# A change to a kernel

A Trainium2 kernel in raw Bass. Each change is traced through the code before it is run; then its result is given, and at the end why.

## The inputs

From the reference program:

~~~python
kernel_name = 'mk_decoder_preln_d1_seqx_r4_ad7e61'
~~~

The reference program's inputs, by name, type and shape:

~~~text
x: float32 [8, 256, 512]
ctx_2048: float32 [8, 256, 512]
L0_attn_Wq: float32 [512, 512]
L0_attn_bq: float32 [512]
L0_attn_Wk: float32 [512, 512]
L0_attn_bk: float32 [512]
L0_attn_Wv: float32 [512, 512]
L0_attn_bv: float32 [512]
L0_attn_Wo: float32 [512, 512]
L0_attn_bo: float32 [512]
L0_xattn_ssm_kernel: float32 [32, 512]
L0_xattn_D: float32 [32]
L0_ffn_Wr: float32 [512, 12]
L0_ffn_br: float32 [12]
L0_ffn_w1: float32 [12, 512, 1280]
L0_ffn_b1: float32 [12, 1280]
L0_ffn_w2: float32 [12, 1280, 512]
L0_ffn_b2: float32 [12, 512]
L0_ffn_Wp1: float32 [512, 256]
L0_ffn_bp1: float32 [256]
L0_ffn_Wp2: float32 [256, 1]
L0_ffn_bp2: float32 [1]
~~~

## The kernel

This version passes the check below. Parts that the changes do not touch are left out, as marked.

~~~python
from contextlib import ExitStack
import concourse.bass as bass
from concourse import mybir
F32 = mybir.dt.float32
F32R = mybir.dt.float32r
I32 = mybir.dt.int32
BF16 = mybir.dt.bfloat16
U32 = mybir.dt.uint32
ACT = mybir.ActivationFunctionType
ALU = mybir.AluOpType
AX_X = mybir.AxisListType.X
P = 128
B, S, D = 8, 256, 512
KD = D // P
TPB = S // P
NT = B * TPB
HEADS = 16
HD = D // HEADS
START, RECENT = 26, 64
NK = START + RECENT
SCALE = float(HD) ** -0.5
EPS = 1e-5
# ... lines 23 to 34 left out
GROUP = 4
# ... lines 36 to 44 left out
WS = KD * FF + KF * D
WC = 512
# ... lines 47 to 60 left out
HALVES = 2
BH = B // HALVES
C_GRP = C_TRASH + 1
NCONST = C_GRP + 2 * BH - 1
def view(ap, off, dims):
    return bass.AP(tensor=ap.tensor, offset=ap.offset + off, ap=[ap.ap[0]] + [list(d) for d in dims])
def bc(ap, n):
    return bass.AP(tensor=ap.tensor, offset=ap.offset, ap=[list(d) for d in ap.ap] + [[0, n]])
class Steps:
    def __init__(self, eng, sem, base=0):
        self.eng, self.sem, self.base, self.n = eng, sem, base, 0
    def do(self, ins):
        self.n += 1
        ins.then_inc(self.sem, 1)
        self.eng.wait_ge(self.sem, self.base + self.n)
def attention(nc, xs, cst, x, wqT, wkT, wvT, woT, bq, bk, bv, bo, consts, qe, taps, diag, kpad):
    with ExitStack() as ctx:
        def sb(name, shape, dt=F32):
            return ctx.enter_context(nc.sbuf_tensor(name, shape, dt))
        def psum(name, shape):
            return ctx.enter_context(nc.psum_tensor(name, shape, F32))
        def sem(name):
            return ctx.enter_context(nc.semaphore(name))
        whi = [sb(n, [P, KD * D], F32R) for n in ("wq_hi", "wk_hi", "wv_hi", "wo_hi")]
        wlo = [sb(n, [P, KD * D], F32R) for n in ("wq_lo", "wk_lo", "wv_lo", "wo_lo")]
# ... lines 86 to 94 stand in the diff
        qkb = sb("qkb", [P, 3, D])
        rc = sb("rc", [P, D])
        rs = sb("rs", [P, D])
        qT = sb("qT", [P, TPB, KD, P])
        kT = sb("kT", [P, KD, NK])
        vv = sb("vv", [NK, D])
        mx = sb("mx", [P, HEADS])
        nmx = sb("nmx", [P, TPB, HEADS])
        pm = sb("pm", [P, TPB, HEADS * NK])
        den = sb("den", [P, TPB, HEADS])
        rden = sb("rden", [P, TPB, HEADS])
        pT = sb("pT", [NK, HEADS * P])
        oh, ol = (sb(n, [P, KD, P], F32R) for n in ("oT_hi", "oT_lo"))
        yo = sb("yo", [P, D])
# ... lines 109 to 115 stand in the diff
        kp = pT[0:SH, 0:KPAD]
        bank = psum("bank", [P, 8, 512])
        ps_t = bank[:, 0]
# ... lines 119 to 127 stand in the diff
        w_rounded, w_split = sem("w_rounded_a"), sem("w_split")
        xh_ready, oh_ready = sem("xh_ready_a"), sem("oh_ready")
        xt_done = sem("xt_done")
        qkt_done = sem("qkt_done")
# ... lines 132 to 134 left out
        p_evac = sem("p_evac")
# ... lines 136 to 145 left out
        dve_step = sem("dve_step")
        pool_step = sem("pool_step")
        stats_done = sem("stats_done")
        aggr_done = sem("aggr_done")
# ... lines 150 to 152 left out
        rstd1_ready = sem("rstd1_ready")
        xn1_ready = sem("xn1_ready")
# ... lines 155 to 177 stand in the diff
        @block.sync
        def _(sp):
            xt = x.rearrange("b (t p) d -> p (b t) d", p=P)
            def load_x(i):
                part = slice(TPB * X_PARTS[i][0], TPB * X_PARTS[i][1])
                sp.dma_start(xs[:, part, :], xt[:, part, :]).then_inc(x_in[i], 16)
            def load_w(j, src, done):
                sp.dma_start(raw[j].rearrange("p (k n) -> p k n", k=KD),
                             src.rearrange("(k p) n -> p k n", p=P)).then_inc(done, 16)
            load_x(0)
            load_w(WQ_, wqT, wq_in)
# ... lines 189 to 197 stand in the diff
            sp.wait_ge(pad_ready, 1)
            sp.dma_start(kpad, kp).then_inc(pad_out, 16)
            sp.wait_ge(pad_out, 16)
        @block.scalar
# ... lines 202 to 208 stand in the diff
            def evac(done, n, dst, src):
                act.wait_ge(done, n)
                nc.scalar.activation(dst, src, ACT.Copy).then_inc(t_evac, 1)
            def round_w(j):
                act.wait_ge((wq_in, wk_in, wv_in, wo_in)[j], 16)
                for f in range(2):
                    part = slice(f * KD * D // 2, (f + 1) * KD * D // 2)
                    nc.scalar.activation(whi[j][:, part], raw[j][:, part], ACT.Copy)\
                        .then_inc(w_rounded, 1)
# ... lines 218 to 224 stand in the diff
                evac(qkt_done, 3 * b + t + 1, qT[:, t].rearrange("p k n -> p (k n)"), ps_t[:])
            def evac_k(b):
                evac(qkt_done, 3 * b + 3, kT[:], ps_t[:].rearrange("p (k n) -> p k n", k=KD)[:, :, 0:NK])
            def exps(b, t, halves=(0, 1), at=4):
                for f in halves:
                    act.wait_ge(nmx_ready, 4 * b + 2 * t + f + 1)
                    for s in range(8 * f, 8 * f + 8):
                        last = nc.scalar.activation(pm[:, t, s * NK:(s + 1) * NK],
                                                    bank[:, at + s // 4, (s % 4) * NK:(s % 4 + 1) * NK], ACT.Exp,
                                                    bias=nmx[:, t, s:s + 1], scale=SCALE,
                                                    accum_out=den[:, t, s:s + 1])
                    last.then_inc(exp_done, 1)
            def evac_pt(b, t):
                for f in range(2):
                    act.wait_ge(pt_done, 4 * b + 2 * t + f + 1)
                    nc.scalar.activation(view(pT[:], f * 8 * P, [[4 * P, 2], [1, 4 * P]]),
                                         ps_s[0:NK, 2 * f:2 * f + 2], ACT.Copy).then_inc(pt_evac, 1)
            def evac_n(b):
                act.wait_ge(nt_done, 2 * b + 1)
                nc.scalar.activation(q_tile(qe, b, 0), ps_tile(ps_t), ACT.Copy).then_inc(t_evac, 1)
# ... lines 245 to 266 stand in the diff
            round_w(WQ_)
# ... lines 268 to 284 stand in the diff
            evac_pt(b, 0)
            exps(b, 1, (1,), 0)
            evac_o(b, 0)
            evac_n(b - 1)
            evac_o(b, 1)
            evac_n(b)
        @block.gpsimd
        def _(pool):
            def rope(b, j, steps):
                idx = p_qkv(b, j)
                pool.wait_ge(p_evac, idx + 1)
                n = P if j < 2 else NK
                src = qkb[0:n, j]
# ... lines 298 to 306 left out
                steps.do(nc.gpsimd.tensor_tensor(full(rc[0:n]), full(src), cos, ALU.mult))
                nc.gpsimd.tensor_tensor(pair(out, 0), pair(rc[0:n], 0), pair(rs[0:n], 0), ALU.subtract)
                nc.gpsimd.tensor_tensor(pair(out, 1), pair(rc[0:n], 1), pair(rs[0:n], 1), ALU.add)\
                    .then_inc(roped, 1)
                pool.wait_ge(roped, roped_index(b, j) + 1)
            def roped_index(b, j):
# ... lines 313 to 375 stand in the diff
                    dve.wait_ge(w_rounded, 2 * j + f + 1)
                    nc.vector.tensor_tensor(wlo[j][:, part], raw[j][:, part], whi[j][:, part].bitcast(F32),
                                            ALU.subtract).then_inc(w_split, 1)
# ... lines 379 to 385 stand in the diff
            def low_o(b, t):
                dve.wait_ge(oh_ready, 2 * b + t + 1)
                nc.vector.tensor_tensor(ol[:], ps_o[:], oh[:].bitcast(F32), ALU.subtract).then_inc(o_evac, 1)
            def rope_first(j):
                dve.wait_ge(p_evac, j + 1)
                n = P if j < 2 else NK
                src, half_ = qkb[0:n, j], HD // 2
# ... lines 393 to 398 left out
                nc.vector.tensor_tensor(pair(rs[0:n], 0), pair(src, 1), sin, ALU.mult)
                nc.vector.tensor_tensor(pair(rs[0:n], 1), pair(src, 0), sin, ALU.mult)
                steps.do(nc.vector.tensor_tensor(full(rc[0:n]), full(src), cos, ALU.mult))
# ... lines 402 to 410 stand in the diff
                                            ALU.mult).then_inc(nmx_ready, 1)
            def softmax_sum(b, t, steps, halves=(0, 1)):
                for f in halves:
                    dve.wait_ge(exp_done, 4 * b + 2 * t + f + 1)
                    probs = view(half(pm, t, f), 0, [[NK, 8], [1, NK]])
# ... lines 416 to 428 stand in the diff
            def variance(b):
                dve.wait_ge(stats1_done, TPB * b + TPB)
                settle()
                for t in range(TPB):
                    nc.vector.bn_aggr(mv1[:, t], stats1[:, t]).then_inc(aggr1_done, 1)
                dve.wait_ge(aggr1_done, TPB * b + TPB)
                nc.vector.tensor_scalar(rstd1[:], mv1[:, :, 1], EPS, None, ALU.add).then_inc(var1_ready, 1)
            def normalise_1(b):
                dve.wait_ge(rstd1_ready, b + 1)
                if not isinstance(b, int) or b:
                    dve.wait_ge(nt_done, TPB * b)
                for t in range(TPB):
                    nc.vector.tensor_scalar(xn1[:, t], xs[:, TPB * b + t], mv1[:, t, 0:1], rstd1[:, t:t + 1],
                                            ALU.subtract, ALU.mult).then_inc(xn1_ready, 1)
# ... lines 443 to 487 stand in the diff
            low_x(0, 0)
# ... lines 489 to 521 stand in the diff
                if f == 0:
                    dve.wait_ge(pv_done, 2 * B - 1)
# ... lines 524 to 543 stand in the diff
        @block.tensor
        def _(pe):
            pe.wait_ge(c_in, 16)
            ident = cst[:, C_ID:C_ID + P]
# ... lines 548 to 571 stand in the diff
                        pe.wait_ge(w_split, 2 * j + k // 2 + 1)
                    part = slice(k * D, (k + 1) * D)
                    nc.tensor.matmul(out, hi[k], whi[j][:, part], start=(k == 0), stop=False)
                    nc.tensor.matmul(out, hi[k], wlo[j][:, part], start=False, stop=False)
                lo_wait()
# ... lines 577 to 596 stand in the diff
                    pe.wait_ge(t_evac, t_qk(b, 2) + 1)
                if free is None:
# ... lines 599 to 607 left out
            def p_t(b, t, f):
                pe.wait_ge(p_ready, 4 * b + 2 * t + f + 1)
                for h in range(8 * f, 8 * f + 8):
                    last = nc.tensor.transpose(ps_s[0:NK, h // 4, (h % 4) * P:(h % 4 + 1) * P],
                                               pm[:, t, h * NK:(h + 1) * NK], ident)
                last.then_inc(pt_done, 1)
            def p_v(b, t, last=False):
                if last and t:
                    pe.wait_ge(pt_evac_last, 2)
# ... lines 617 to 623 stand in the diff
                        head, at = 4 * k + g, (4 * g + k) * P
# ... lines 625 to 682 stand in the diff
            pe.wait_ge(exp_done, 4 * b + 3)
            p_v(b, 0)
            pe.wait_ge(pt_evac, 4 * b + 2)
# ... lines 686 to 697 stand in the diff
    with ExitStack() as ctx:
        def sb(name, shape, dt=F32):
            return ctx.enter_context(nc.sbuf_tensor(name, shape, dt))
        def sem(name):
            return ctx.enter_context(nc.semaphore(name))
# ... lines 703 to 709 left out
        stats = sb("stats_c", [P, NT, 6])
        mv = sb("mv_c", [P, NT, 2])
        rstd = sb("rstd_c", [P, NT])
        nmr = sb("nmr_c", [P, NT])
        power = sb("power_c", [P, 1])
        wr_sb = sb("wr_sb", [P, KD, HD])
        br_sb = sb("br_sb", [P, E])
        xn = sb("xn_c", [P, 2, D])
# ... lines 718 to 721 left out
        ps = ctx.enter_context(nc.psum_tensor("ps_b", [P, 8, 512], F32))
# ... lines 723 to 734 left out
        stats_done, aggr = sem("stats_done_c"), sem("aggr_c")
# ... lines 736 to 738 left out
        xt_done = sem("xt_done_c")
# ... lines 740 to 762 left out
        def _(sp):
# ... lines 764 to 774 left out
            def store(n):
                rows = slice(token_tile(n) * P, (token_tile(n) + 1) * P)
                sp.wait_ge(x2_ready, n + 1)
                sp.dma_start(x2d[rows], xs[:, token_tile(n)]).then_inc(x2_out, 16)
                sp.wait_ge(xn_ready, n + 1)
                sp.dma_start(xnd[rows], xn[:, n % 2]).then_inc(xn_out[n % 2], 16)
# ... lines 781 to 787 left out
            sp.dma_start(br_sb[:], br.partition_broadcast(P)).then_inc(small_in, 16)
# ... lines 789 to 804 left out
        def _(pool):
# ... lines 806 to 821 left out
            def inverse_std(n):
                pool.wait_ge(aggr, n + 1)
                r = rstd[:, n:n + 1]
                nc.gpsimd.tensor_scalar(r, mv[:, n, 1:2], EPS, None, ALU.add).then_inc(scaled, 1)
                pool.wait_ge(scaled, 2 * n + 1)
                nc.gpsimd.tensor_tensor(r, r, power[:], ALU.pow).then_inc(rstd_ready, 1)
                pool.wait_ge(rstd_ready, n + 1)
                m = nmr[:, n:n + 1]
                nc.gpsimd.tensor_tensor(m, mv[:, n, 0:1], r, ALU.mult).then_inc(scaled, 1)
# ... lines 831 to 848 left out
        def _(act):
# ... lines 850 to 868 left out
            def normalise(n):
                act.wait_ge(nmr_ready, n + 1)
                if n > 1:
                    act.wait_ge(xt_done, n - 1)
                    act.wait_ge(xn_out[n % 2], 16 * (n // 2))
                nc.scalar.activation(xn[:, n % 2], xs[:, token_tile(n)], ACT.Identity, bias=nmr[:, n:n + 1],
                                     scale=rstd[:, n:n + 1]).then_inc(xn_ready, 1)
            def evac_x(n):
                act.wait_ge(xt_done, n + 1)
                if n >= B:
                    act.wait_ge(lt_done, n // GROUP - 1)
                if n < IN_TURNED:
                    ins = nc.scalar.activation(split_row(xT[:, n % B]), gap_view(1), ACT.Copy)
                else:
                    ins = nc.scalar.activation(xT[:, n % B], ps[:, 2 + n % 2], ACT.Copy)
                ins.then_inc(xt_evac, 1)
                return ins
# ... lines 886 to 927 left out
        def _(pe):
# ... lines 929 to 950 left out
            def sum_t(n):
# ... lines 952 to 956 left out
                for l in range(LB):
                    at = (l * B + b) * S + t * P
                    last = nc.tensor.transpose(sums_slot(n, l), res[:, at:at + P], ident)
                last.then_inc(rt_done, 1)
            def x_t(n):
                pe.wait_ge(xn_ready, n + 1)
                free_banks(HALF + 7 + 2 * n if n < IN_TURNED else SH)
                if n > IN_TURNED + 1:
                    pe.wait_ge(xt_evac, n - 1)
                for k in range(KD):
                    last = nc.tensor.transpose(turned_slot(n, k), xn[:, n % 2, k * P:(k + 1) * P], ident)
                last.then_inc(xt_done, 1)
# ... lines 969 to 1016 left out
        def _(dve):
            v = nc.vector
            def contract(h):
# ... lines 1020 to 1034 left out
                v.tensor_reduce(view(res[:], h * CH, [[S, LB * B], [1, CH]]),
                                view(o, 0, [lb_o, [CH, CH], [1, CH]]), AX_X, ALU.add).then_inc(res_ready, 1)
# ... lines 1037 to 1049 left out
            def take_logits(g):
                dve.wait_ge(logit_done, g + 1)
                first = token_tile(GROUP * g)
# ... lines 1053 to 1075 left out
def route(nc, cst, prob, w_hi, w_lo, split_done, wcat, b2, b2_sb, b2_in, b2_ready, xnd, first, tabs):
    gidx, sidx, wt, eid, tstart_i, wexp = tabs
    gi, xg, gi_ready, g_in = first
    with ExitStack() as ctx:
        def sb(name, shape, dt=F32):
            return ctx.enter_context(nc.sbuf_tensor(name, shape, dt))
        def psum(name, shape):
            return ctx.enter_context(nc.psum_tensor(name, shape, F32))
        def sem(name):
            return ctx.enter_context(nc.semaphore(name))
# ... lines 1086 to 1102 left out
        PLACE, TILE = NT * P, NT * COLS
# ... lines 1104 to 1110 left out
        dve_step = sem("dve_step_r")
# ... lines 1112 to 1120 left out
        def value_hot(k):
            at = 2 * PLACE + (k % 2) * 2 * TILE
# ... lines 1123 to 1183 left out
        def _(dve):
            v = nc.vector
            steps = Steps(dve, dve_step)
# ... lines 1187 to 1294 left out
def experts(nc, cst, w_hi, w_lo, stage, stage_in, split_done, wcat, b2, b2_sb, b2_in, b2_ready, b1_sb, xnd, x2d, x2,
# ... lines 1296 to 1299 left out
    with ExitStack() as ctx:
        def sb(name, shape, dt=F32):
            return ctx.enter_context(nc.sbuf_tensor(name, shape, dt))
        def psum(name, shape):
            return ctx.enter_context(nc.psum_tensor(name, shape, F32))
        def sem(name):
            return ctx.enter_context(nc.semaphore(name))
# ... lines 1307 to 1319 left out
        ps_t = psum("ps_td", [P, 3, 512])
# ... lines 1321 to 1342 left out
        def _(sp):
            def load(e, slot):
                n = first_tile(sp, e - 1, 1)
                row = sp.snap(e * D) if not isinstance(e, int) else e * D
                for c in range(NCHUNK):
                    at = sp.snap(e * (P * WS) + c * WC)
# ... lines 1349 to 1362 left out
            for h in range(HALVES):
                part = slice(h * NT // HALVES, (h + 1) * NT // HALVES)
# ... lines 1365 to 1372 left out
        def _(dve):
            def split(e, c):
                n = e * NCHUNK + c
                at = (e % 2) * WS + c * WC
                hi, lo = (view(w[:], at, [[1, WC]]) for w in (w_hi, w_lo))
# ... lines 1378 to 1405 left out
        def _(pool):
# ... lines 1407 to 1409 left out
            def settle(k):
                nc.gpsimd.tensor_tensor(tick[:, k:k + 1], wt[:, 0:1], wt[:, 0:1], ALU.add)
# ... lines 1412 to 1467 left out
        def _(act):
# ... lines 1469 to 1471 left out
            def evac_x(i):
                act.wait_ge(x_done, i + 1)
                act.wait_ge(xl_ready, i + 1)
                nc.scalar.activation(xf[:], ps_x[:], ACT.Copy)
                nc.scalar.activation(xh[:], ps_x[:], ACT.Copy).then_inc(xh_ready, 1)
# ... lines 1477 to 1515 left out
        def _(pe):
# ... lines 1517 to 1521 left out
            def x_t(i, j, par):
                pe.wait_ge(g_in[par], 16 * j + 16)
                pe.wait_ge(xh_ready, i + 1)
                for k in range(KD):
                    last = nc.tensor.transpose(ps_x[:, k * P:(k + 1) * P], xg[:, par, k * P:(k + 1) * P], ident)
                last.then_inc(x_done, 1)
            def part(w, e, at, n):
# ... lines 1529 to 1581 left out
def finish(nc, cst, x2, x2_in, end, gate, out):
# ... lines 1583 to 1585 left out
    with ExitStack() as ctx:
        def sb(name, shape, dt=F32):
            return ctx.enter_context(nc.sbuf_tensor(name, shape, dt))
        def psum(name):
            return ctx.enter_context(nc.psum_tensor(name, [P, HALVES, 512], F32))
        def sem(name):
            return ctx.enter_context(nc.semaphore(name))
# ... lines 1593 to 1608 left out
        def _(sp):
            dst = out.rearrange("b (t p) d -> p (b t) d", p=P)
# ... lines 1611 to 1693 left out
        def sb(stack, name, shape, dt=F32):
            return stack.enter_context(nc.sbuf_tensor(name, shape, dt))
# ... lines 1696 to 1706 left out
                xs = sb(early, "xs", [P, NT, D])
# ... lines 1708 to 1792 left out
~~~

## The check

Each version is built for the chip and then run in the instruction-level simulator with its race detector on. The run must end, and the outputs must be finite and agree with the reference within bounds. A version can fail by a data race, a semaphore race, a deadlock, NaN or inf, wrong values, a read of memory that it has not written, or a refusal by the build. The simulator fills memory that was never written with NaN and refuses most reads of bytes that still belong to an earlier tile.

## Change 1, to the kernel above

~~~diff
--- before.py
+++ after.py
@@ -86,9 +86,9 @@
         raw = [qe[:, j * KD * D:(j + 1) * KD * D] for j in range(4)]
         WQ_, WK_, WV_, WO_ = range(4)
         bias_q, bias_k, bias_v, bias_o = (sb(n, [P, D]) for n in ("bias_q", "bias_k", "bias_v", "bias_o"))
-        stats = sb("stats", [P, NT, 6])
-        mv = sb("mv", [P, NT, 2])
-        rstd = sb("rstd", [P, NT])
+        stats = sb("stats", [P, TPB, 6])
+        mv = sb("mv", [P, TPB, 2])
+        rstd = sb("rstd", [P, TPB])
         xn = sb("xn", [P, TPB, D])
         xh, xl = (sb(n, [P, TPB, KD, P], F32R) for n in ("xT_hi", "xT_lo"))
         xkh, xkl = (sb(n, [P, KD, NK], F32R) for n in ("xkT_hi", "xkT_lo"))
@@ -109,7 +109,7 @@
         stats1 = sb("stats1", [P, TPB, 6])
         mv1 = sb("mv1", [P, TPB, 2])
         rstd1 = sb("rstd1", [P, TPB])
-        power = sb("power", [P, NT])
+        power = sb("power", [P, TPB])
         turn = sb("turn_a", [P, 1])
         xn1 = sb("xn1", [P, TPB, D])
         dd = sb("dd", [SH, 1])
@@ -119,9 +119,11 @@
         ps_o = bank[:, 1].rearrange("p (k n) -> p k n", k=KD)
         ps_p = bank[:, 2:4]
         ps_s = bank[:, 4:8]
-        X_PARTS = ((0, 1), (1, 2), (2, 4), (4, B))
+        X_PARTS = ((0, 1), (1, 2), (2, 3), (3, B))
+        X_LAST = len(X_PARTS) - 1
         x_in = [sem(f"x_in{i}") for i in range(len(X_PARTS))]
-        c_in, wq_in, wk_in, wv_in, wo_in, b_in = (sem(n) for n in ("c_in", "wq_in", "wk_in", "wv_in", "wo_in", "b_in"))
+        c_in, wq_in, wk_in, wv_in, wo_in = (sem(n) for n in ("c_in", "wq_in", "wk_in", "wv_in", "wo_in"))
+        b_in, bvo_in = sem("b_in"), sem("bvo_in")
         var_ready = sem("var_ready")
         std_ready = sem("std_ready")
         xn_ready = sem("xn_ready")
@@ -155,23 +157,45 @@
         nt_done = sem("nt_done")
         power_ready = sem("power_ready")
         taps_in, pad_zero, pad_ready, pad_out = (sem(n) for n in ("taps_in", "pad_zero", "pad_ready", "pad_out"))
+        def static(b, n):
+            return isinstance(b, int) and b < n
         def t_xt(b, t):
-            return (t, 5 + t)[b] if isinstance(b, int) and b < 2 else 7 * b - 4 + t
+            if static(b, 2):
+                return (t, 5 + t)[b]
+            return 7 * b - 4 if t == 0 else 7 * b - 3
         def t_qk(b, j):
-            if isinstance(b, int) and b < 2:
+            if static(b, 2):
                 return 5 * b + 2 + j
-            return 7 * b + (-1, 0, 2)[j]
+            return 7 * b + (-1, 1, 2)[j]
         def t_nt(b, t):
             if not isinstance(b, int) or b < B - 2:
-                return 7 * b + (12, 15)[t]
+                return 7 * b + (12, 14)[t]
             return 7 * B - 4 + 2 * (b - B + 2) + t
+        QKV_BANK, WO_BANK = (0, 1, 0, 1), (0, 1)
         def p_qkv(b, j):
-            return 4 + 6 * (b - 1) + (0, 1, 2, 4)[j] if not isinstance(b, int) or b else j
-        def p_wo(b, t, last):
-            return 4 + 6 * b + (t if last else (3, 5)[t])
-        bank_qkv0, bank_qkv, bank_wo, bank_wo_last = (0, 1, 0, 1), (0, 1, 0, 0), (1, 1), (0, 1)
+            if static(b, 1):
+                return j
+            return 6 * b + (-2, -1, 0, 2)[j]
+        def p_wo(b, t):
+            if static(b, B) and b == B - 1:
+                return 6 * b + 4 + t
+            return 6 * b + (7, 9)[t]
+        def p_before_qkv(b, j):
+            if static(b, 1):
+                return (None, None, 0, 1)[j]
+            if static(b, 2) and j == 0:
+                return p_qkv(0, 2)
+            if static(b, 2) and j == 1:
+                return p_qkv(0, 3)
+            return (p_wo(b - 2, 0), p_wo(b - 2, 1), p_qkv(b, 0), p_qkv(b, 1))[j]
+        def p_before_wo(b, t):
+            if static(b, B) and b == B - 1:
+                return p_wo(b - 1, t)
+            return p_qkv(b + 1, 2 + t)
         def key_part(t):
             return ((0, START, 0), (P - RECENT, P, START))[t]
+        def x_bank(b, t):
+            return bank[:, 4] if static(b, 1) and t == 1 else ps_t[:]
         def half(buf, t, f):
             return buf[:, t, f * 8 * NK:(f + 1) * 8 * NK]
         block = ctx.enter_context(nc.Block())
@@ -189,9 +213,9 @@
             sp.dma_start(dd[:], diag.rearrange("(h a) -> h a", a=1)).then_inc(taps_in, 16)
             sp.wait_ge(pad_zero, 1)
             sp.dma_start(kp[:, P - 1:P - 1 + D], taps).then_inc(taps_in, 16)
-            load_x(1)
             load_w(WK_, wkT, wk_in)
             load_w(WV_, wvT, wv_in)
+            load_x(1)
             load_w(WO_, woT, wo_in)
             load_x(2)
             load_x(3)
@@ -202,7 +226,7 @@
         def _(act):
             act.dma_start(cst[:], consts).then_inc(c_in, 16)
             act.wait_ge(c_in, 16)
-            for t, src in ((bias_q, bq), (bias_k, bk), (bias_v, bv), (bias_o, bo)):
+            for t, src in ((bias_q, bq), (bias_k, bk)):
                 act.dma_start(t[:], src.partition_broadcast(P)).then_inc(b_in, 16)
             act.sem_inc(pt_evac, 1)
             act.sem_inc(o_evac, 1)
@@ -218,7 +242,7 @@
             def evac_x(b, t):
                 lo, hi, at = key_part(t)
                 act.wait_ge(xt_done, 2 * b + t + 1)
-                ps = ps_t[:].rearrange("p (k n) -> p k n", k=KD)
+                ps = x_bank(b, t).rearrange("p (k n) -> p k n", k=KD)
                 nc.scalar.activation(xkh[:, :, at:at + hi - lo], ps[:, :, lo:hi], ACT.Copy)
                 nc.scalar.activation(xh[:, t], ps, ACT.Copy).then_inc(xh_ready, 1)
             def evac_q(b, t):
@@ -245,22 +269,19 @@
             def evac_o(b, t):
                 act.wait_ge(pv_done, 2 * b + t + 1)
                 nc.scalar.activation(oh[:], ps_o[:], ACT.Copy).then_inc(oh_ready, 1)
-            def batch(b, late, x_next, last):
-                if not last:
-                    evac_x(b + 1, 1)
-                exps(b, 0)
+            def batch(b, late, x_next):
+                exps(b, 0, (0,))
+                evac_x(b + 1, 1)
+                exps(b, 0, (1,))
                 evac_pt(b, 0)
                 if late:
                     evac_n(b - 1)
+                exps(b, 1)
+                evac_q(b + 1, 0)
                 evac_o(b, 0)
-                if not last:
-                    evac_q(b + 1, 0)
-                exps(b, 1)
-                if not last:
-                    evac_q(b + 1, 1)
                 evac_pt(b, 1)
-                if not last:
-                    evac_k(b + 1)
+                evac_q(b + 1, 1)
+                evac_k(b + 1)
                 evac_o(b, 1)
                 if x_next:
                     evac_x(b + 2, 0)
@@ -268,17 +289,19 @@
             evac_x(0, 0)
             evac_x(0, 1)
             round_w(WK_)
+            for t, src in ((bias_v, bv), (bias_o, bo)):
+                act.dma_start(t[:], src.partition_broadcast(P)).then_inc(bvo_in, 16)
+            round_w(WV_)
             evac_q(0, 0)
-            round_w(WV_)
             evac_q(0, 1)
+            evac_k(0)
             round_w(WO_)
-            evac_k(0)
             evac_x(1, 0)
             act.wait_ge(pad_out, 16)
-            batch(0, False, True, False)
+            batch(0, False, True)
             with act.Fori(1, B - 2) as b:
-                batch(b, True, True, False)
-            batch(B - 2, True, False, False)
+                batch(b, True, True)
+            batch(B - 2, True, False)
             b = B - 1
             exps(b, 0)
             exps(b, 1, (0,), 0)
@@ -313,63 +336,64 @@
                 return 3 * b + j
             def inverse_std(b):
                 pool.wait_ge(var1_ready, b + 1)
-                nc.gpsimd.tensor_tensor(rstd1[:], rstd1[:], power[:, 0:TPB], ALU.pow).then_inc(rstd1_ready, 1)
-            def batch(b, late, last):
+                nc.gpsimd.tensor_tensor(rstd1[:], rstd1[:], power[:], ALU.pow).then_inc(rstd1_ready, 1)
+            def first_std(b):
+                pool.wait_ge(var_ready, b + 1)
+                nc.gpsimd.tensor_tensor(rstd[:], rstd[:], power[:], ALU.pow).then_inc(std_ready, 1)
+            def batch(b, late, x_next):
+                if x_next:
+                    first_std(b + 2)
                 if late:
                     inverse_std(b - 1)
-                if not last:
-                    steps = Steps(pool, pool_step, base=3 * b)
-                    for j in range(3):
-                        rope(b + 1, j, steps)
+                steps = Steps(pool, pool_step, base=3 * b)
+                for j in range(3):
+                    rope(b + 1, j, steps)
             nc.gpsimd.memset(kp, 0.0).then_inc(pad_zero, 1)
             nc.gpsimd.memset(power[:], -0.5).then_inc(power_ready, 1)
             pool.wait_ge(power_ready, 1)
-            def first_std(n, lo, hi):
-                pool.wait_ge(var_ready, n + 1)
-                r = rstd[:, lo:hi]
-                nc.gpsimd.tensor_tensor(r, r, power[:, lo:hi], ALU.pow).then_inc(std_ready, 1)
-            first_std(0, 0, TPB)
-            first_std(1, TPB, 2 * TPB)
+            first_std(0)
             pool.wait_ge(c_in, 16)
-            first_std(2, 2 * TPB, 4 * TPB)
-            batch(0, False, False)
-            first_std(3, 4 * TPB, NT)
-            with pool.Fori(1, B - 1) as b:
-                batch(b, True, False)
-            batch(B - 1, True, True)
+            first_std(1)
+            batch(0, False, True)
+            with pool.Fori(1, B - 2) as b:
+                batch(b, True, True)
+            batch(B - 2, True, False)
+            inverse_std(B - 2)
             inverse_std(B - 1)
         @block.vector
         def _(dve):
             steps = Steps(dve, dve_step)
-            def stats_of(i):
-                dve.wait_ge(x_in[i], 16)
-                for n in range(TPB * X_PARTS[i][0], TPB * X_PARTS[i][1]):
-                    nc.vector.bn_stats(stats[:, n], xs[:, n]).then_inc(stats_done, 1)
-            def variance_of(lo, hi):
-                dve.wait_ge(stats_done, hi)
-                for n in range(lo, hi):
-                    nc.vector.bn_aggr(mv[:, n], stats[:, n]).then_inc(aggr_done, 1)
-                dve.wait_ge(aggr_done, hi)
-                nc.vector.tensor_scalar(rstd[:, lo:hi], mv[:, lo:hi, 1], EPS, None, ALU.add).then_inc(var_ready, 1)
+            def stats_of(b, t):
+                part = min(b, X_LAST) if isinstance(b, int) else X_LAST
+                dve.wait_ge(x_in[part], 16)
+                nc.vector.bn_stats(stats[:, t], xs[:, TPB * b + t]).then_inc(stats_done, 1)
+            def variance_of(b):
+                dve.wait_ge(stats_done, TPB * b + TPB)
+                if not isinstance(b, int):
+                    settle()
+                for t in range(TPB):
+                    nc.vector.bn_aggr(mv[:, t], stats[:, t]).then_inc(aggr_done, 1)
+                dve.wait_ge(aggr_done, TPB * b + TPB)
+                nc.vector.tensor_scalar(rstd[:], mv[:, :, 1], EPS, None, ALU.add).then_inc(var_ready, 1)
             def settle():
                 nc.vector.tensor_tensor(turn[:], bias_o[:, 0:1], bias_o[:, 0:1], ALU.add)
             def normalise(b, t):
-                if not isinstance(b, int) or b:
+                dve.wait_ge(std_ready, b + 1)
+                if not static(b, 1):
                     dve.wait_ge(xt_done, 2 * b + t - 1)
-                i = 2 * b + t
-                nc.vector.tensor_scalar(xn[:, t], xs[:, i], mv[:, i, 0:1], rstd[:, bass.ds(i, 1)],
+                nc.vector.tensor_scalar(xn[:, t], xs[:, TPB * b + t], mv[:, t, 0:1], rstd[:, t:t + 1],
                                         ALU.subtract, ALU.mult).then_inc(xn_ready, 1)
-            def add_bias(b, j, bank):
+            def add_bias(b, j):
                 dve.wait_ge(qkv_done, 4 * b + j + 1)
                 n = P if j < 2 else NK
-                if not isinstance(b, int) or b:
+                if not static(b, 1):
                     if j < 3:
                         dve.wait_ge(qkt_done, 3 * b + j - 2)
                     else:
                         dve.wait_ge(pv_done, 2 * b)
                 dst = vv[:] if j == 3 else qkb[0:n, j]
                 bias = (bias_q, bias_q, bias_k, bias_v)[j]
-                nc.vector.tensor_tensor(dst, ps_p[0:n, bank], bias[0:n], ALU.add).then_inc(p_evac, 1)
+                nc.vector.tensor_tensor(dst, ps_p[0:n, QKV_BANK[j]], bias[0:n], ALU.add).then_inc(p_evac, 1)
             def split_w(j):
                 for f in range(2):
                     part = slice(f * KD * D // 2, (f + 1) * KD * D // 2)
@@ -379,7 +403,7 @@
             def low_x(b, t):
                 lo, hi, at = key_part(t)
                 dve.wait_ge(xh_ready, 2 * b + t + 1)
-                ps = ps_t[:].rearrange("p (k n) -> p k n", k=KD)
+                ps = x_bank(b, t).rearrange("p (k n) -> p k n", k=KD)
                 nc.vector.tensor_tensor(xkl[:, :, at:at + hi - lo], ps[:, :, lo:hi],
                                         xkh[:, :, at:at + hi - lo].bitcast(F32), ALU.subtract)
                 nc.vector.tensor_tensor(xl[:, t], ps, xh[:, t].bitcast(F32), ALU.subtract).then_inc(t_evac, 1)
@@ -402,9 +426,9 @@
                 nc.vector.tensor_tensor(pair(src, 0), pair(rc[0:n], 0), pair(rs[0:n], 0), ALU.subtract)
                 nc.vector.tensor_tensor(pair(src, 1), pair(rc[0:n], 1), pair(rs[0:n], 1), ALU.add).then_inc(roped, 1)
                 dve.wait_ge(roped, j + 1)
-            def softmax_top(b, t, steps, at=4):
+            def softmax_top(b, t, steps, halves=(0, 1), at=4):
                 dve.wait_ge(s_done, 2 * b + t + 1)
-                for f in range(2):
+                for f in halves:
                     sc = view(bank[:], (at + 2 * f) * 512, [[512, 2], [NK, 4], [1, NK]])
                     steps.do(nc.vector.tensor_reduce(view(mx[:], 8 * f, [[4, 2], [1, 4]]), sc, AX_X, ALU.max))
                     nc.vector.tensor_scalar(nmx[:, t, 8 * f:8 * f + 8], mx[:, 8 * f:8 * f + 8], -SCALE, None,
@@ -416,13 +440,11 @@
                     d, rd = den[:, t, 8 * f:8 * f + 8], rden[:, t, 8 * f:8 * f + 8]
                     steps.do(nc.vector.reciprocal(rd, d))
                     nc.vector.tensor_tensor(probs, probs, bc(rd, NK), ALU.mult).then_inc(p_ready, 1)
-            def residual(b, t, last, steps):
+            def residual(b, t, steps):
                 dve.wait_ge(wo_done, 2 * b + t + 1)
                 i = 2 * b + t
-                bank = (bank_wo_last if last else bank_wo)[t]
-                ins = nc.vector.tensor_tensor(yo[:], ps_p[:, bank], bias_o[:], ALU.add)
-                ins.then_inc(p_evac, 1)
-                dve.wait_ge(p_evac, p_wo(b, t, last) + 1)
+                nc.vector.tensor_tensor(yo[:], ps_p[:, WO_BANK[t]], bias_o[:], ALU.add).then_inc(p_evac, 1)
+                dve.wait_ge(p_evac, p_wo(b, t) + 1)
                 steps.do(nc.vector.tensor_tensor(xs[:, i], xs[:, i], yo[:], ALU.add))
                 settle()
                 nc.vector.bn_stats(stats1[:, t], xs[:, i]).then_inc(stats1_done, 1)
@@ -443,45 +465,59 @@
             def evac_n(b):
                 dve.wait_ge(nt_done, TPB * b + TPB)
                 nc.vector.tensor_copy(q_tile(qe, b, 1), ps_tile(ps_t)).then_inc(t_evac, 1)
-            def batch(b, late, x_next, last, steps):
-                softmax_top(b, 0, steps)
-                if isinstance(b, int) and b == 0:
-                    low_x(1, 0)
-                if not last:
-                    low_x(b + 1, 1)
-                if isinstance(b, int) and b == 0:
+            def batch(b, late, x_next, more, steps):
+                first = not late
+                if not first:
+                    add_bias(b, 3)
+                softmax_top(b, 0, steps, (0,))
+                if first:
+                    normalise(b + 1, 0)
+                    normalise(b + 1, 1)
+                else:
+                    low_o(b - 1, 1)
+                    low_x(b + 1, 0)
+                softmax_top(b, 0, steps, (1,))
+                if first:
+                    dve.wait_ge(bvo_in, 32)
+                    add_bias(b, 3)
+                    low_x(b + 1, 0)
+                else:
+                    residual(b - 1, 1, steps)
+                low_x(b + 1, 1)
+                softmax_sum(b, 0, steps, (0,))
+                if not first:
+                    variance(b - 1)
+                softmax_sum(b, 0, steps, (1,))
+                if first:
+                    stats_of(2, 0)
+                    stats_of(2, 1)
+                    variance_of(2)
+                add_bias(b + 1, 0)
+                if not first:
+                    normalise_1(b - 1)
+                add_bias(b + 1, 1)
+                softmax_top(b, 1, steps)
+                add_bias(b + 1, 2)
+                if first:
                     split_w(WO_)
-                    stats_of(2)
-                    variance_of(2 * TPB, 4 * TPB)
-                    dve.wait_ge(std_ready, 3)
                 if x_next:
                     normalise(b + 2, 0)
+                if more:
+                    stats_of(b + 3, 0)
+                if x_next:
                     normalise(b + 2, 1)
-                if late:
-                    variance(b - 1)
-                softmax_sum(b, 0, steps)
-                if not last:
-                    add_bias(b + 1, 0, bank_qkv[0])
-                    add_bias(b + 1, 1, bank_qkv[1])
-                if late:
-                    normalise_1(b - 1)
-                if not last:
-                    add_bias(b + 1, 2, bank_qkv[2])
-                softmax_top(b, 1, steps)
+                softmax_sum(b, 1, steps)
+                if not first:
+                    evac_n(b - 1)
+                if more:
+                    stats_of(b + 3, 1)
                 low_o(b, 0)
-                softmax_sum(b, 1, steps)
-                residual(b, 0, last, steps)
-                if late:
-                    evac_n(b - 1)
-                if not last:
-                    add_bias(b + 1, 3, bank_qkv[3])
-                low_o(b, 1)
-                if x_next:
-                    low_x(b + 2, 0)
-                residual(b, 1, last, steps)
-            stats_of(0)
-            variance_of(0, TPB)
-            dve.wait_ge(std_ready, 1)
+                if more:
+                    variance_of(b + 3)
+                residual(b, 0, steps)
+            stats_of(0, 0)
+            stats_of(0, 1)
+            variance_of(0)
             normalise(0, 0)
             normalise(0, 1)
             split_w(WQ_)
@@ -489,33 +525,24 @@
             low_x(0, 1)
             dve.wait_ge(taps_in, 32)
             nc.vector.tensor_tensor(kp[:, P - 1:P], kp[:, P - 1:P], dd[:], ALU.add).then_inc(pad_ready, 1)
-            stats_of(1)
-            variance_of(TPB, 2 * TPB)
+            split_w(WK_)
             dve.wait_ge(c_in, 16)
-            dve.wait_ge(b_in, 64)
-            add_bias(0, 0, bank_qkv0[0])
-            rope_first(0)
-            split_w(WK_)
-            add_bias(0, 1, bank_qkv0[1])
-            rope_first(1)
+            dve.wait_ge(b_in, 32)
+            for j in range(3):
+                add_bias(0, j)
+                rope_first(j)
             split_w(WV_)
-            add_bias(0, 2, bank_qkv0[2])
-            rope_first(2)
-            dve.wait_ge(std_ready, 2)
-            normalise(1, 0)
-            normalise(1, 1)
-            add_bias(0, 3, bank_qkv0[3])
+            stats_of(1, 0)
+            stats_of(1, 1)
+            variance_of(1)
+            batch(0, False, True, True, steps)
             per_batch = 10
-            head = Steps(dve, dve_step, base=steps.n)
-            batch(0, False, True, False, head)
-            stats_of(3)
-            variance_of(4 * TPB, NT)
-            dve.wait_ge(std_ready, 4)
-            with dve.Fori(1, B - 2) as b:
-                loop = Steps(dve, dve_step, base=steps.n + per_batch * b)
-                batch(b, True, True, False, loop)
+            with dve.Fori(1, B - 3) as b:
+                loop = Steps(dve, dve_step, base=steps.n + per_batch * (b - 1))
+                batch(b, True, True, True, loop)
             assert loop.n == per_batch, loop.n
-            tail = Steps(dve, dve_step, base=steps.n + per_batch * (B - 2))
+            tail = Steps(dve, dve_step, base=steps.n + per_batch * (B - 4))
+            batch(B - 3, True, True, False, tail)
             batch(B - 2, True, False, False, tail)
             def take_pt(f):
                 dve.wait_ge(pt_done, 4 * B - 1 + f)
@@ -524,20 +551,26 @@
                 nc.vector.tensor_copy(view(pT[:], f * 8 * P, [[4 * P, 2], [1, 4 * P]]), ps_s[0:NK, 2 * f:2 * f + 2])\
                     .then_inc(pt_evac_last, 1)
             b = B - 1
-            softmax_top(b, 0, tail)
-            softmax_top(b, 1, tail, 0)
+            add_bias(b, 3)
+            softmax_top(b, 0, tail, (0,))
+            low_o(b - 1, 1)
+            softmax_top(b, 0, tail, (1,))
+            residual(b - 1, 1, tail)
+            softmax_sum(b, 0, tail, (0,))
+            softmax_top(b, 1, tail, (0,), 0)
+            softmax_sum(b, 0, tail, (1,))
+            softmax_top(b, 1, tail, (1,), 0)
             variance(b - 1)
-            softmax_sum(b, 0, tail)
             softmax_sum(b, 1, tail, (0,))
             normalise_1(b - 1)
             take_pt(0)
             low_o(b, 0)
             softmax_sum(b, 1, tail, (1,))
             take_pt(1)
-            residual(b, 0, True, tail)
+            residual(b, 0, tail)
             evac_n(b - 1)
             low_o(b, 1)
-            residual(b, 1, True, tail)
+            residual(b, 1, tail)
             variance(B - 1)
             normalise_1(B - 1)
             evac_n(B - 1)
@@ -548,24 +581,27 @@
             def free_t(idx):
                 if not isinstance(idx, int) or idx:
                     pe.wait_ge(t_evac, idx)
-            def free_p(idx):
-                if not isinstance(idx, int) or idx > 1:
-                    pe.wait_ge(p_evac, idx - 1)
-            def transposes(idx, done, src, rows):
-                free_t(idx)
+            def free_p(before):
+                if before is not None:
+                    pe.wait_ge(p_evac, before + 1)
+            def transposes(done, src, rows, out):
                 for k in range(KD):
-                    last = nc.tensor.transpose(ps_t[:, k * P:k * P + rows], src[0:rows, k * P:(k + 1) * P],
+                    last = nc.tensor.transpose(out[:, k * P:k * P + rows], src[0:rows, k * P:(k + 1) * P],
                                                ident[0:rows, 0:rows])
                 last.then_inc(done, 1)
             def x_t(b, t):
                 pe.wait_ge(xn_ready, 2 * b + t + 1)
-                transposes(t_xt(b, t), xt_done, xn[:, t], P)
+                if not static(b, 1):
+                    free_t(t_xt(b, t))
+                transposes(xt_done, xn[:, t], P, x_bank(b, t))
             def qk_t(b, j):
                 pe.wait_ge(roped, 3 * b + j + 1)
-                transposes(t_qk(b, j), qkt_done, qkb[:, j], P if j < 2 else NK)
+                free_t(t_qk(b, j))
+                transposes(qkt_done, qkb[:, j], P if j < 2 else NK, ps_t)
             def n_t(b, t):
                 pe.wait_ge(xn1_ready, 2 * b + t + 1)
-                transposes(t_nt(b, t), nt_done, xn1[:, t], P)
+                free_t(t_nt(b, t))
+                transposes(nt_done, xn1[:, t], P, ps_t)
             def three_terms(out, hi, lo, j, first, lo_wait):
                 for k in range(KD):
                     if first and k % 2 == 0:
@@ -577,20 +613,19 @@
                 for k in range(KD):
                     last = nc.tensor.matmul(out, lo[k], whi[j][:, k * D:(k + 1) * D], start=False, stop=(k == KD - 1))
                 return last
-            def project(b, j, bank):
-                free_p(p_qkv(b, j))
+            def project(b, j):
+                free_p(p_before_qkv(b, j))
                 t = 1 if j else 0
                 pe.wait_ge(xh_ready, 2 * b + t + 1)
                 n = P if j < 2 else NK
                 hi, lo = ([a[:, j, k] if j < 2 else c[:, k] for k in range(KD)] for a, c in ((xh, xkh), (xl, xkl)))
-                three_terms(ps_p[0:n, bank], hi, lo, (WQ_, WQ_, WK_, WV_)[j], isinstance(b, int) and b == 0,
+                three_terms(ps_p[0:n, QKV_BANK[j]], hi, lo, (WQ_, WQ_, WK_, WV_)[j], static(b, 1),
                             lambda: pe.wait_ge(t_evac, t_xt(b, t) + 1)).then_inc(qkv_done, 1)
-            def w_o(b, t, last):
-                free_p(p_wo(b, t, last))
+            def w_o(b, t):
+                free_p(p_before_wo(b, t))
                 pe.wait_ge(oh_ready, 2 * b + t + 1)
                 hi, lo = ([a[:, k] for k in range(KD)] for a in (oh, ol))
-                three_terms(ps_p[:, (bank_wo_last if last else bank_wo)[t]], hi, lo, WO_,
-                            isinstance(b, int) and b == 0,
+                three_terms(ps_p[:, WO_BANK[t]], hi, lo, WO_, static(b, 1) and t == 0,
                             lambda: pe.wait_ge(o_evac, 2 * b + t + 2)).then_inc(wo_done, 1)
             def scores(b, t, free=None, at=4):
                 if t == 0:
@@ -617,7 +652,7 @@
                 else:
                     pe.wait_ge(pt_evac, 4 * b + 2 * t + 3)
                 if t == 0:
-                    pe.wait_ge(p_evac, 4 + 6 * b)
+                    pe.wait_ge(p_evac, p_qkv(b, 3) + 1)
                 pe.wait_ge(o_evac, 2 * b + t + 1)
                 for k in range(KD):
                     for g in range(4):
@@ -625,58 +660,51 @@
                         last = nc.tensor.matmul(ps_o[g * HD:(g + 1) * HD, k], vv[:, head * HD:(head + 1) * HD],
                                                 pT[:, at:at + P], start=True, stop=True)
                 last.then_inc(pv_done, 1)
-            def batch(b, late, x_next, last):
-                scores(b, 0)
-                if isinstance(b, int) and b == 0:
-                    x_t(1, 0)
-                if not last:
-                    x_t(b + 1, 1)
-                    project(b + 1, 0, bank_qkv[0])
-                    project(b + 1, 1, bank_qkv[1])
+            def batch(b, late, x_next):
+                if late:
+                    w_o(b - 1, 1)
+                x_t(b + 1, 1)
+                project(b + 1, 0)
+                project(b + 1, 1)
                 p_t(b, 0, 0)
                 p_t(b, 0, 1)
-                if not last:
-                    project(b + 1, 2, bank_qkv[2])
                 if late:
                     n_t(b - 1, 0)
                 scores(b, 1)
+                project(b + 1, 2)
                 p_v(b, 0)
-                if not last:
-                    qk_t(b + 1, 0)
-                w_o(b, 0, last)
-                if not last:
-                    qk_t(b + 1, 1)
+                qk_t(b + 1, 0)
+                project(b + 1, 3)
                 p_t(b, 1, 0)
-                if not last:
-                    project(b + 1, 3, bank_qkv[3])
                 if late:
                     n_t(b - 1, 1)
                 p_t(b, 1, 1)
-                if not last:
-                    qk_t(b + 1, 2)
+                qk_t(b + 1, 1)
+                w_o(b, 0)
+                qk_t(b + 1, 2)
                 p_v(b, 1)
+                scores(b + 1, 0)
                 if x_next:
                     x_t(b + 2, 0)
-                w_o(b, 1, last)
             x_t(0, 0)
             x_t(0, 1)
-            project(0, 0, bank_qkv0[0])
-            project(0, 1, bank_qkv0[1])
-            project(0, 2, bank_qkv0[2])
-            qk_t(0, 0)
-            project(0, 3, bank_qkv0[3])
-            qk_t(0, 1)
-            qk_t(0, 2)
-            batch(0, False, True, False)
+            for j in range(3):
+                project(0, j)
+            for j in range(3):
+                qk_t(0, j)
+            scores(0, 0)
+            project(0, 3)
+            x_t(1, 0)
+            batch(0, False, True)
             with pe.Fori(1, B - 2) as b:
-                batch(b, True, True, False)
-            batch(B - 2, True, False, False)
+                batch(b, True, True)
+            batch(B - 2, True, False)
             def four_banks_free():
                 pe.wait_ge(t_evac, t_qk(B - 1, 2) + 1)
-                pe.wait_ge(p_evac, p_wo(B - 2, 1, False) + 1)
+                pe.wait_ge(p_evac, p_wo(B - 2, 1) + 1)
                 pe.wait_ge(o_evac, 2 * B - 1)
             b = B - 1
-            scores(b, 0)
+            w_o(b - 1, 1)
             scores(b, 1, four_banks_free, 0)
             p_t(b, 0, 0)
             p_t(b, 0, 1)
@@ -686,12 +714,12 @@
             p_t(b, 1, 0)
             n_t(b - 1, 0)
             pe.wait_ge(exp_done, 4 * b + 4)
-            w_o(b, 0, True)
+            w_o(b, 0)
             pe.wait_ge(pt_evac, 4 * b + 3)
             p_t(b, 1, 1)
             n_t(b - 1, 1)
             p_v(b, 1, True)
-            w_o(b, 1, True)
+            w_o(b, 1)
             n_t(b, 0)
             n_t(b, 1)
 def convolution(nc, xs, cst, qe, res, ctx_rev, kpad, prob, wr, br, b1, b1_sb, x2d, xnd, acc):
~~~

### Trace

1. The hunks, in order.
 - `stats`, `mv`, `rstd`, `power` shrink from NT (16) columns to TPB (2).
 - `X_PARTS` becomes (0,1),(1,2),(2,3),(3,8). `b_in` is split and `bvo_in` added.
 - The index functions `t_xt`, `t_qk`, `t_nt`, `p_qkv`, `p_wo` change. `p_before_qkv`, `p_before_wo` and `x_bank` are new; `x_bank` puts tile (0,1) in bank 4.
 - SP issues `load_x(1)` after WV. ACT loads bias_v and bias_o later, on `bvo_in`.
 - ACT, Pool, DVE and PE batches are reordered: `scores(b+1,0)` comes late in PE's batch b, after `p_v(b,1)`, and `w_o(b,1)`, `low_o(b,1)`, `residual(b,1)`, `add_bias(b,3)` move across batch boundaries.
 - DVE's loop is `Fori(1, B-3)`; Pool's is `Fori(1, B-2)`.

2. Are the two-column statistics overwritten too early? Batch b runs `normalise(b+2,0)`, `stats_of(b+3,0)`, `normalise(b+2,1)`, and later `variance_of(b+3)`. The middle call writes only `stats`, last read by `variance_of(b+2)`, which waited on `aggr_done`. `mv` and `rstd` are rewritten after both normalises: `variance_of(b+3)` first waits for the `stats_done` increment of `stats_of(b+3,1)`, which comes after both on the same strict-FIFO engine. Pool's `pow` on `rstd` is finished, since normalise waited `std_ready >= b+3`. Counts: `stats_done` reaches 2b+2 for block b, and batch 0 makes blocks 2 and 3, batches 1 to 4 make 4 to 7. Complete and in order.

3. Pool's side: `first_std(0)`, `first_std(1)`, batch 0 does 2, the loop b=1..5 does 3..7. `first_std(b+2)` needs `variance_of(b+2)`, made in DVE batch b-1, or for b=0 before `add_bias(1,0)`. `inverse_std(b-1)` follows, then the ropes; DVE issues `variance(b-1)` before `add_bias(b+1,0)`. No cycle. The last two inversions are 6 and 7.

4. Could DVE read a bias too early? `add_bias(0,0..2)` use bias_q and bias_k after `b_in >= 32`, two loads of 16. bias_v and bias_o are waited for by `dve.wait_ge(bvo_in, 32)`. `settle` also reads bias_o: `variance_of(0)` to `(3)` skip it by `isinstance`, and the first `residual` is after the wait.

5. Does `p_evac` match DVE's order? Batch 0 start: 0,1,2 for q,q,k; then v(0)=3; (1,0)=4, (1,1)=5, (1,2)=6; residual(0,0)=7. Batch 1: (1,3)=8, residual(0,1)=9, then 10, 11, 12, residual(1,0)=13. Formulae: `p_qkv(1,3)=6+2=8`, `p_wo(0,1)=9`, `p_qkv(2,0)=10`, `p_wo(1,0)=13`. Tail: v(7)=44, `p_wo(6,1)=45`, then 46 and 47. All agree.

6. Bank reuse in `ps_p`. PE bank index 0 takes q0(b+1), k(b+1), wo(b,0); index 1 takes q1(b+1), v(b+1), wo(b,1). The predecessors are `p_wo(b-2,0)` and `p_wo(b-2,1)` for q, q for k and v, and `p_qkv(b+1,2+t)` for wo. At b=1 the static branches name k(0) and v(0); at b=7 wo follows wo(6,t). Each overwrite therefore waits for its reader.

7. `t_evac` on the single `ps_t` bank. Batch 0 gives x(0)=0,1, qk(0)=2,3,4, x(1)=5,6, qk(1)=7,8,9, x(2,0)=10. Batch 1's PE order is x(2,1)=11, n(0,0)=12, qk(2,0)=13, n(0,1)=14, qk(2,1)=15, qk(2,2)=16, x(3,0)=17. The formulae give 7·2-3=11, 12, 13, 14, 15, 16 and 7·3-4=17. At the end, qk(7,2)=51, and n(6), n(7) are 52 to 55. ACT and DVE both increment it, but each transpose waits for the whole earlier count, so the increments are ordered.

8. The exception is x(0,0) and x(0,1), with no `free_t`. They are in banks 0 and 4, both are counted by DVE's in-order `low_x`, and bank 4 is next written by `scores(0,0)`, which waits `t_evac >= 5`. ACT may read bank 4 while DVE reads bank 0, which are different banks, so no collision of the kind the Trainium skill's PSUM page describes.

9. Operands overwritten across batches.
 - `oh`, `ol`: `evac_o(b,0)` waits `pv_done >= 2b+1`; that p_v follows `w_o(b-1,1)` on PE, whose matmuls complete in program order by the skill's TensorE page.
 - `xh`, `xkh`: x_t(b+2,0) follows `project(b+1,3)`, and x_t(1,0) follows project(0,3).
 - `qT`, `kT`: qk_t(b+1,1) and qk_t(b+1,2) follow `scores(b,1)`.
 - `vv`: `add_bias(b,3)` waits `pv_done >= 2b`; `p_v(b,0)` waits for `p_qkv(b,3)+1`.
 - `raw` of WO shares `qe`: `evac_n(0)` needs `normalise_1(0)`, issued after `split_w(WO_)` on DVE.

10. Can a middle batch hang, b=3? PE's `w_o(2,1)` needs v(3) and low_o(2,1); DVE issues both early, with scores(3,0) and x_t(4,0) already done in batch 2. Then residual(2,1) and low_x(4,1) free the q projections. p_t(3,0) needs softmax_sum(3,0), before `normalise_1(2)`; n_t(2,0) comes after and needs that. scores(3,1) needs ACT's evac_pt(3,0), issued before exps(3,1). Project k follows, freed by q0's add_bias. qk_t(4,0) needs evac_n(2) on ACT, placed before exps(3,1). n_t(2,1) needs evac_q(4,0); qk_t(4,1) needs DVE's evac_n, after softmax_sum(3,1), whose p_ready frees p_t(3,1,*). p_v(3,1) needs `o_evac >= 8`: one initial plus seven low_o up to (3,0). The ring is open.

11. Batch 0: add_bias(0,3) needs project(0,3), issued after scores(0,0), with split_w(WV_) already done. round_w(WO_) precedes evac_x(1,0), and SP loads WO independently. `w_o(0,0)` waits `w_split` for WO, written by `split_w(WO_)` earlier in DVE's batch. `w_o(0,1)` follows it on PE.

12. Step counters: the three rope_first steps plus 4+4+1 give 12. The first loop trip has base 12+10·0 and does 4+4+2=10. Four trips end at 52, which equals `tail`'s base 12+10·4. The new `halves` argument sits before `at`, and the calls `(0,), 0` match.

13. Tail: scores(7,1) into banks 0 to 3 waits `t_evac >= 52`, `p_evac >= 46` and `o_evac >= 15`; DVE does low_o(6,1) and residual(6,1) before asking for that score. The interleaved sums and tops keep `nmx_ready` and `p_ready` in order. w_o(7,0) waits `exp_done >= 4b+4` for bank 2. The middle of `scores` is left out, so its `pt_evac` wait is not verified.

14. Weighing: no fault was found. The riskiest new access is the early `scores(b+1,0)` over banks 4 to 7 and the new `kT`; `pe.wait_ge(t_evac, t_qk(b, 2) + 1)` closes `kT`, and PE's preceding `p_v(b,1)` waits for `pt_evac` on those banks. A pass is forecast.

Verdict before the run: it passes the check (chance of passing: 86 in 100).

### Result

The version passed the check. It also gave the right result on a Trainium2 chip.

## Why change 1 passed

A near version failed with a semaphore race:

~~~text
SemaphoreRace: DVE (I-548) waits for semaphore $109 b_in >= 32, which can be met by Activation (I-70) (incremented it to 16), Activation (I-71) (incremented it to 32) and also by Activation (I-86) (incremented it to 48), Activation (I-87) (incremented it to 64): on hardware the wait may pass after either.
~~~

From that version to this one (the hunks that bear on the fault; 4 others are left out):

~~~diff
--- before.py
+++ after.py
@@ -123,5 +123,6 @@
         X_LAST = len(X_PARTS) - 1
         x_in = [sem(f"x_in{i}") for i in range(len(X_PARTS))]
-        c_in, wq_in, wk_in, wv_in, wo_in, b_in = (sem(n) for n in ("c_in", "wq_in", "wk_in", "wv_in", "wo_in", "b_in"))
+        c_in, wq_in, wk_in, wv_in, wo_in = (sem(n) for n in ("c_in", "wq_in", "wk_in", "wv_in", "wo_in"))
+        b_in, bvo_in = sem("b_in"), sem("bvo_in")
         var_ready = sem("var_ready")
         std_ready = sem("std_ready")
@@ -290,5 +291,5 @@
             round_w(WK_)
             for t, src in ((bias_v, bv), (bias_o, bo)):
-                act.dma_start(t[:], src.partition_broadcast(P)).then_inc(b_in, 16)
+                act.dma_start(t[:], src.partition_broadcast(P)).then_inc(bvo_in, 16)
             round_w(WV_)
             evac_q(0, 0)
@@ -470,18 +471,20 @@
                     add_bias(b, 3)
                 softmax_top(b, 0, steps, (0,))
-                if not first:
+                if first:
+                    normalise(b + 1, 0)
+                    normalise(b + 1, 1)
+                else:
                     low_o(b - 1, 1)
-                low_x(b + 1, 0)
+                    low_x(b + 1, 0)
                 softmax_top(b, 0, steps, (1,))
-                if not first:
+                if first:
+                    dve.wait_ge(bvo_in, 32)
+                    add_bias(b, 3)
+                    low_x(b + 1, 0)
+                else:
                     residual(b - 1, 1, steps)
                 low_x(b + 1, 1)
-                if first:
-                    split_w(WV_)
-                    dve.wait_ge(b_in, 64)
                 softmax_sum(b, 0, steps, (0,))
-                if first:
-                    add_bias(b, 3)
-                else:
+                if not first:
                     variance(b - 1)
                 softmax_sum(b, 0, steps, (1,))
~~~

The easiest place to break was the bias loads. The change moves bias_v and bias_o later on ACT, after `round_w(WK_)`, and DVE now starts its first additions after `dve.wait_ge(b_in, 32)` instead of 64.

In the near version the late pair also used `.then_inc(b_in, 16)`. The message lists I-70 and I-71 taking `b_in` to 16 and 32, and I-86 and I-87 to 48 and 64. ACT issues the late pair without waiting for DVE's wait or for the first pair to land, so all four could feed I-548's threshold; I-70/I-71 are likely the q and k loads.

The rule is in the message, and the Trainium skill's DMA page gives the reason: a DMA posts its 16 in pieces as engines finish, and a later DMA's early pieces can fill an earlier one's count, so 32 need not mean that bias_q and bias_k have landed.

`b_in, bvo_in = sem("b_in"), sem("bvo_in")` leaves `b_in` a total of 32, and `dve.wait_ge(bvo_in, 32)` is likewise a full total, placed before `add_bias(b, 3)`. Each wait therefore needs every increment its semaphore gets.

The kernel before the change was safe with one semaphore because its `dve.wait_ge(b_in, 64)` asked for all four loads. How often the near version would misread on a chip was not run.

The trace in hindsight. The forecast was right. Step 4 decided the place that broke the near version: it counted "two loads of 16" against `b_in >= 32` and found the `bvo_in` wait before bias_v. It did not ask why the two pairs need separate semaphores, which is the reason the split matters, and step 14 named `scores(b+1,0)` as the riskiest access instead. The recounts hold: `p_evac` 44 to 47, `t_evac` 51 to 55, and steps 12 to 52. The part of `scores` left out, admitted in step 13, also carries step 10's claim that `scores(3,1)` waits for `evac_pt(3,0)`; the result settles that doubt for this simulator run and the chip run reported.

To carry over. When a group of DMAs on one semaphore is split so that some are issued later, check that each wait asks for the total of all increments that may be in flight on its semaphore; a partial threshold needs its own semaphore, unless the increments it does not count are ordered after the wait or after the increments it counts.
